# A change to a kernel

A Trainium2 kernel in raw Bass. Each change is traced through the code before it is run; then its result is given, and at the end why.

## The inputs

From the reference program:

~~~python
kernel_name = 'mk_decoder_postln_d2_seqx_r8_1e1409'
~~~

The reference program's inputs, by name, type and shape:

~~~text
x: float32 [32, 64, 256]
ctx_2048: float32 [32, 64, 256]
L0_attn_wq: float32 [2048, 256]
L0_attn_wk: float32 [512, 256]
L0_attn_wv: float32 [512, 256]
L0_attn_wo: float32 [256, 2048]
L0_xattn_w_in: float32 [192, 64]
L0_xattn_b_in: float32 [192]
L0_xattn_w_out: float32 [64, 64]
L0_xattn_b_out: float32 [64]
L0_xattn_w_ct: float32 [64, 64]
L0_xattn_b_ct: float32 [64]
L0_ffn_gate_w: float32 [256, 8]
L0_ffn_up_w: float32 [256, 1024]
L0_ffn_down_w: float32 [1024, 256]
L0_ffn_expert_weight: float32 [256, 256]
L0_ffn_ln_gamma: float32 [256]
L0_ffn_ln_beta: float32 [256]
L1_attn_w_qkv: float32 [256, 8192]
L1_attn_w_z: float32 [256, 4096]
L1_attn_w_b: float32 [256, 32]
L1_attn_w_a: float32 [256, 32]
L1_attn_conv_w: float32 [8192, 4]
L1_attn_dt_bias: float32 [32]
L1_attn_a_log: float32 [32]
L1_attn_norm_w: float32 [128]
L1_attn_w_out: float32 [4096, 256]
L1_xattn_gamma: float32 []
L1_ffn_gate_w: float32 [64, 256]
L1_ffn_w_gate: float32 [64, 96, 256]
L1_ffn_w_up: float32 [64, 96, 256]
L1_ffn_w_down: float32 [64, 256, 96]
~~~

## The kernel

This version passes the check below. Parts that the changes do not touch are left out, as marked.

~~~python
import itertools
from contextlib import ExitStack
import concourse.bass as bass
import numpy as np
from concourse import mybir
F32 = mybir.dt.float32
BF16 = mybir.dt.bfloat16
ALU = mybir.AluOpType
ACT = mybir.ActivationFunctionType
AX = mybir.AxisListType
P = 128
D = 256
DC = D // P
# ... lines 14 to 18 left out
START = 1
# ... lines 20 to 27 left out
    def sb(self, name, shape, dt=F32):
        return self.ctx.enter_context(self.nc.sbuf_tensor(f"{self.stage}_{name}", shape, dt))
# ... lines 30 to 64 left out
def stage_lightning(nc, src, dst, A):
# ... lines 66 to 68 left out
    N = TS * P
# ... lines 70 to 78 left out
    LAG = 10
    with ExitStack() as ctx:
# ... lines 81 to 104 left out
        bank = [[m.ps(f"bank{u}{k}") for k in range(4)] for u in U]
# ... lines 106 to 134 left out
        with nc.Block() as block:
# ... lines 136 to 238 left out
            def _(act):
                with act.Fori(0, TURNS) as turn:
                    for k, u in steps:
# ... lines 242 to 244 left out
                        if k == 0:
                            act.copy(xT[u][:, :, :].rearrange("p c n -> p (c n)"), b[:, :]).then_inc(xT_ready[u], 1)
                        elif V0 <= k < S0:
                            act.copy(v[u][:, k - V0, :], b[:, :]).then_inc(v_ready[u], 1)
                        elif O0 <= k < Y0:
                            t, gp, s = (k - O0) // HKV, (k - O0) % HKV // 2, (k - O0) % 2
                            act.copy(oT[u][:, t, gp * 2 * G:(gp + 1) * 2 * G, s * SEQ:s * SEQ + SEQ],
                                     b[:, :].rearrange("p (h n) -> p h n", h=2 * G)).then_inc(o_ready[u], 1)
            @block.vector
            def _(dve):
                dve.wait_ge(turn_in, START + 32)
                half = P // 2
                with dve.Fori(0, TURNS) as turn:
                    for k, u in steps:
                        b = bank[u][k % 4]
                        if 1 <= k < V0:
# ... lines 261 to 265 left out
                            dve.tensor_tensor(c[0:half, :], b[half:P, :], sin[half:P, :], ALU.mult)
                            dve.tensor_tensor(c[half:P, :], b[0:half, :], sin[0:half, :], ALU.mult)\
# ... lines 268 to 300 left out
class Rows:
    K, E, CAP = 8, 64, 512
    BASE, RANKS = D, D + 4
    WIDTH = RANKS + E // 4
    TOP = 2 * E * CAP
# ... lines 306 to 310 left out
def fill_tables(sp, xbuf, ytok, blank, unit, sem):
    xrows = xbuf[bass.ds(unit * Rows.CAP, Rows.CAP), :].rearrange("(p b) w -> p b w", p=P)
    yrows = ytok[bass.ds(unit * (ROWS * Rows.K // Rows.E), ROWS * Rows.K // Rows.E), :].rearrange("(p b) d -> p b d", p=P)
    sp.dma_start(xrows, blank[:, :].unsqueeze(1).broadcast_to([P, Rows.CAP // P, Rows.WIDTH])).then_inc(sem, 16)
    sp.dma_start(yrows, blank[:, 0:D].unsqueeze(1).broadcast_to([P, ROWS * Rows.K // Rows.E // P, D])).then_inc(sem, 16)
def stage_banded(nc, src, ctxt, xc, ident, qd, kd, A, early_weights):
    H, DH, T, PARTS = 16, 8, D, 3
    QB, KB = T // P, T // P
    KW = P + P // 2
    FIRST = [i * (T - KW) for i in range(QB)]
    NEAR, FULL = PARTS * PARTS * DH, PARTS * PARTS * DH + PARTS
    SLOTS, RING, GROUP, LAG, FIRSTS = 4, 8, 4, 28, 4
# ... lines 323 to 326 left out
    def timeline():
        for g in range(plan["prepare"], UNITS + plan["store"] - H + 1):
            if 0 <= g < UNITS:
                yield "S", g
# ... lines 331 to 339 left out
    with ExitStack() as ctx:
# ... lines 341 to 350 left out
        band, band16 = m.sb("band", [P, QB * KW]), m.sb("band16", [P, QB * KW], BF16)
# ... lines 352 to 360 left out
        K = [m.sb(f"K{u}", [FULL, H, T], BF16) for u in range(SLOTS)]
        V = [m.sb(f"V{u}", [P, KB, H, 32]) for u in range(SLOTS)]
        top = [m.sb(f"top{u}", [P, QB, H]) for u in range(2)]
        toprest = [m.sb(f"toprest{u}", [P, QB, H]) for u in range(2)]
        toppart = [m.sb(f"toppart{u}", [P, QB, PARTS, H], BF16) for u in range(2)]
# ... lines 366 to 392 left out
        with nc.Block() as block:
            @block.sync
            def _(sp):
# ... lines 396 to 405 left out
                for what, t in timeline():
# ... lines 407 to 416 left out
                    elif what == "spread":
# ... lines 418 to 420 left out
                        for i in range(PARTS):
                            sp.wait_ge(split_step, START + t * SPLITS + min(2 * i + 1, SPLITS))
                            for half, scratch, rows in ((0, qd, (i,)), (1, kd, (i, i + PARTS) if i + 1 < PARTS else (i,))):
                                for row in rows:
                                    sp.dma_start(scratch[u, row * DH:row * DH + DH, :].rearrange("d (j c) -> j d c", c=T),
                                                 part[u][:, i, half, :]).then_inc(spread_in[u], 16)
# ... lines 427 to 445 left out
            def _(pe):
                pe.wait_ge(early_in, START + 16 * len(early))
                held = None
                for what, n in timeline():
# ... lines 450 to 467 left out
                    elif what == "S":
# ... lines 469 to 478 left out
                        pe.matmul(b[:, 0:QB * KW], ident16[:, :], band16[:, :], start=True, stop=False, skip_group_check=True)
                        for i in range(QB):
# ... lines 481 to 483 left out
                    elif what == "turn":
# ... lines 485 to 487 left out
                        for i in range(QB):
# ... lines 489 to 543 left out
            def _(act):
# ... lines 545 to 547 left out
                for what, n in timeline():
# ... lines 549 to 554 left out
                    elif what == "turn":
# ... lines 556 to 558 left out
                        act.copy(topT[n % 2][:, :], misc[0:PARTS * H, 0:T]).then_inc(topT_ready, 1)
# ... lines 560 to 564 left out
                    elif what == "unload":
                        act.wait_ge(out_filled, since(n * GROUP + GROUP))
                        act.wait_ge(sort_filled, since(n - 1))
                        act.copy(oraw[n % 2][:, :, :].rearrange("p a q -> p (a q)"), out[:, :]).then_inc(oraw_ready, 1)
# ... lines 569 to 575 left out
            def _(dve):
                dve.wait_ge(weights_in, START + 16 * len(loads))
                for what, n in timeline():
                    u = n % 2
                    if what == "S" and n % 2:
# ... lines 581 to 583 left out
                        dve.tensor_reduce(top[t % 2][:, :, j:j + 2].rearrange("p i j -> p j i"),
                                          near[n // 2 % 2][:, :].rearrange("p (a k) -> p a k", a=2)[:, :, 0:QB * KW]
                                          .rearrange("p a (i k) -> p a i k", i=QB),
# ... lines 587 to 663 left out
class Split:
    TILES, PARTS, DH, WIDTH = 2, 3, 8, D
    SHAPE = [P, PARTS, 2, D]
    @classmethod
    def spread(cls, sp, part, qd, kd, u, sem, done, landed):
        for i in range(cls.PARTS):
            sp.wait_ge(sem, START + done + i + 1)
            for half, scratch, copies in ((0, qd, (i,)), (1, kd, (i, i + cls.PARTS) if i + 1 < cls.PARTS else (i,))):
                for row in copies:
                    sp.dma_start(scratch[u, row * cls.DH:row * cls.DH + cls.DH, :].rearrange("d (j c) -> j d c", c=cls.WIDTH),
                                 part[:, i, half, :]).then_inc(landed, 16)
def stage_cross(nc, xc, qd, kd, rows, xbuf, early_weights, A):
    H, DH, T, PARTS = 16, 8, D, 3
    QB, KB = T // P, T // P
    NEAR, FULL = PARTS * PARTS * DH, PARTS * PARTS * DH + PARTS
    SLOTS, RING, GROUP, LAG, FIRSTS = 4, 8, 4, 32, 8
    UNITS, HELD = TILES * H, Split.TILES
    SCALE = float(np.float32(1.0) / np.sqrt(np.float32(DH)))
    E, CHOSEN = Rows.E, Rows.K
    TOP = Rows.TOP
    PAIR = range(2)
# ... lines 685 to 690 left out
    def timeline(plan, main=""):
        for g in range(min(0, *plan.values()), UNITS + max(plan.values()) + 1):
            if "S" in main and 0 <= g < UNITS:
                yield "S", g
# ... lines 695 to 706 left out
    with ExitStack() as ctx:
# ... lines 708 to 716 left out
        K = [m.sb(f"K{u}", [FULL, H, T], BF16) for u in range(SLOTS)]
        V = [m.sb(f"V{u}", [P, KB, H, 32]) for u in range(SLOTS)]
        top, toprest = ([m.sb(f"{n}{u}", [P, QB, H]) for u in PAIR] for n in ("top", "toprest"))
        toppart = [m.sb(f"toppart{u}", [P, QB, PARTS, H], BF16) for u in PAIR]
        topT = [m.sb(f"topT{u}", [PARTS * H, T], BF16) for u in PAIR]
        prob = [m.sb(f"prob{k_}", [P, KB, T]) for k_ in range(RING)]
        oraw, rden = [m.sb(f"oraw{u}", [P, 2, T]) for u in PAIR], [m.sb(f"rden{u}", [P, QB * H]) for u in PAIR]
# ... lines 724 to 728 left out
        expd, chance, left, mask, before, chosen, spot, address = (
            [m.sb(f"{n}{u}", [P, E]) for u in PAIR] for n in ("expd", "chance", "left", "mask", "before", "chosen", "spot", "address"))
# ... lines 731 to 757 left out
        with nc.Block() as block:
# ... lines 759 to 798 left out
            def _(pe):
# ... lines 800 to 805 left out
                for what, n in timeline(PE_PLAN, "SCV"):
                    if what == "S":
# ... lines 808 to 815 left out
                        for i in range(QB):
# ... lines 817 to 858 left out
                    elif what == "turn":
# ... lines 860 to 863 left out
                        for i in range(QB):
# ... lines 865 to 867 left out
                    elif what == "sort":
                        pe.wait_ge(oraw_ready, since(n + 1))
                        take((oT_ready, since(n + 1)))
                        for a in range(2):
                            for i in range(QB):
# ... lines 873 to 875 left out
                    elif what == "back":
                        pe.wait_ge(oT_ready, since(n + 1))
                        take((ln[n % 2].r, START + n // 2 + 1))
                        for i in range(QB):
# ... lines 880 to 897 left out
            def _(act):
                for what, n in timeline(ACT_PLAN, "C"):
# ... lines 900 to 905 left out
                    elif what.startswith("cast"):
# ... lines 907 to 914 left out
                        act.copy(part[u][:, i, :, :], rest[u][:, :, :] if i else xc[:, n, :, :]).then_inc(cast_ready, 1)
# ... lines 916 to 922 left out
                    elif what == "mid":
                        if n >= FLIPPED:
# ... lines 925 to 927 left out
                            act.copy(yT[t % 2][:, :, :].rearrange("p k r -> p (k r)"), misc[:, 0:T]).then_inc(yT_ready, 1)
                        if n < TILES:
# ... lines 930 to 933 left out
                            for b in range(2):
                                act.copy(V[n % SLOTS][:, :, :, :].rearrange("p i (a g b) e -> p b (i a) g e", a=2, b=2)[:, b, :, :, 16 * b:16 * b + DH],
                                         misc[:, T:2 * T].rearrange("p (k g b d) -> p b k g d", g=4, b=2, d=DH)[:, b, :, :, :]).then_inc(v_ready, 1)
                    elif what == "turn":
# ... lines 938 to 940 left out
                        act.copy(topT[u][:, :], misc[0:PARTS * H, 0:T]).then_inc(topT_ready, 1)
                    elif what == "unload":
                        act.wait_ge(out_filled, since(n * GROUP + GROUP))
                        act.wait_ge(sort_filled, since(n - 1))
                        act.copy(oraw[u][:, :, :].rearrange("p a q -> p (a q)"), out[:, :]).then_inc(oraw_ready, 1)
# ... lines 946 to 956 left out
            def _(dve):
                dve.wait_ge(weights_in, START + 16 * 2)
                for what, n in timeline(DVE_PLAN, "S"):
# ... lines 960 to 965 left out
                    if what == "S":
                        if u:
# ... lines 968 to 970 left out
                            dve.tensor_reduce(top[t % 2][:, :, j:j + 3:2].rearrange("p i j -> p j i"),
                                              near[n // 2 % 2][:, :].rearrange("p (a i k) -> p a i k", a=2, i=QB),
                                              AX.X, ALU.max, negate=True).then_inc(top_ready, 1)
                    elif what == "ratio":
# ... lines 975 to 979 left out
                        dve.tensor_tensor(oT[u][:, :].rearrange("p (h d) -> p h d", d=DH), by_head[:, :, 0:DH],
                                          rden[u][:, :].unsqueeze(2).broadcast_to([P, QB * H, DH]), ALU.mult).then_inc(oT_ready, 1)
# ... lines 982 to 1011 left out
                    elif what == "number":
# ... lines 1013 to 1017 left out
                        dve.scalar_tensor_tensor(out=chosen[u][:, :], in0=pos, scalar=float(Rows.CAP), in1=mask[u][:, :],
# ... lines 1019 to 1033 left out
            def _(pool):
# ... lines 1035 to 1052 left out
                for what, n in timeline(POOL_PLAN):
# ... lines 1054 to 1084 left out
                    elif what.startswith("send"):
# ... lines 1086 to 1089 left out
                        pool.indirect_dma_start(xbuf, bass.IndirectOffsetOnAxis(ap=to[u][:, k:k + 1], axis=0), rows.row[:, n, :], None,
                                                bounds_check=Rows.E * Rows.CAP - 1, oob_is_err=False).then_inc(scattered[u], 16)
def stage_moe(nc, xc, dst, qd, kd, xbuf, ytok, A):
    E, K, CAP = Rows.E, Rows.K, Rows.CAP
    QB = CAP // P
    WIDTH = Rows.WIDTH
    U32 = mybir.dt.uint32
    with ExitStack() as outer:
        m = Mem(nc, outer, "moe")
        rows = Rows(m)
        PAIRS = E // 2
        B = S = range(2)
        ident, rank = m.sb("ident", [P, P]), m.sb("rank", [P, K])
        weight = m.sb("share", [P, TILES, K])
        w = [m.sb(f"w{b}", [P, DC, 3, P]) for b in B]
        wd = [[m.sb(f"wd{b}{s}", [P, D]) for s in S] for b in B]
        consts_in, w_in, wd_in = m.sem("consts_in"), m.sems("w_in", 2), m.sems("wd_in", 2)
        def upper(sp, i):
            sp.dma_start(w[i % 2][:, :, :, :].rearrange("p c j f -> p (c j f)"), A["moe_w"][i * P:i * P + P, :]).then_inc(w_in[i % 2], 16)
        def lower(sp, i):
            for s in S:
                k = 2 * i + s
                sp.dma_start(wd[i % 2][s][:, :], A["moe_wd"][k * P:k * P + P, :]).then_inc(wd_in[i % 2], 16)
        def early_weights(sp):
            sp.dma_start(ident[:, :], A["ident"]).then_inc(consts_in, 16)
            sp.dma_start(rank[:, :], A["rank"]).then_inc(consts_in, 16)
            for i in range(2):
                upper(sp, i)
                lower(sp, i)
# ... lines 1119 to 1125 stand in the diff
            XG, Y, LOAD = QB * WIDTH, QB * D, K * D
            arena = m.sb("arena", [P, 2 * (INPUTS * XG + RESULTS * Y)])
            def cut(first, length, inner):
                return arena[:, first:first + length].rearrange("p (b w) -> p b w", w=inner)
            xg = [[cut((2 * b + s) * XG, XG, WIDTH) for s in S] for b in range(INPUTS)]
            y = [[cut(2 * INPUTS * XG + (2 * b + s) * Y, Y, D) for s in S] for b in range(RESULTS)]
            spare = m.sb("spare", [P, K, D])
            yg = [cut(u * LOAD, LOAD, D) for u in range(SLOTS - 1)] + [spare[:, :, :]]
            part, out = ([m.sb(f"{n}{u}", [P, D]) for u in range(RING)] for n in ("part", "out"))
            diag = [m.sb(f"diag{u}", [P, TURNED, P]) for u in range(RING)]
            power, eps = m.sb("power", [P, 1]), m.sb("eps", [P, 1])
            waiter, var, rstd, shift = ([m.sb(f"{n}{u}", [P, 1]) for u in range(RING)] for n in ("waiter", "var", "rstd", "shift"))
            st, mv = [m.sb(f"st{u}", [P, 6]) for u in range(RING)], [m.sb(f"mv{u}", [P, 2]) for u in range(RING)]
# ... lines 1139 to 1145 stand in the diff
            UP = (slice(0, SEQ), slice(SEQ, P))
            GATE = (((slice(0, 64), slice(0, 64)), (slice(64, 96), slice(96, 128))), ((slice(64, 128), slice(64, 128)), (slice(0, 32), slice(32, 64))))
            LATE = (slice(96, 128), slice(32, 64))
            EMPTY = (slice(64, 96), slice(0, 32))
            blank = m.sem("blank")
            x_in, sent = [m.sems(f"x_in{b}", 2) for b in range(INPUTS)], [m.sems(f"sent{b}", 2, 0) for b in range(RESULTS)]
            x_filled, g_filled, y_filled, u_filled = m.sems("x_filled", 2), m.sems("g_filled", 2), m.sems("y_filled", 2), m.sem("u_filled")
            x0_ready, x1_ready, cur_ready = m.sems("x0_ready", 2), m.sems("x1_ready", 2), m.sems("cur_ready", 2)
            g_ready, late_ready, h_ready, y_ready, y_free = (m.sems(n, 2) for n in ("g_ready", "late_ready", "h_ready", "y_ready", "y_free"))
# ... lines 1155 to 1159 left out
            with nc.Block() as block:
                @block.sync
                def _(sp):
                    def inputs(i, s):
                        k = 2 * i + s
                        slots = xbuf[k * CAP:k * CAP + CAP, :].rearrange("(p b) w -> p b w", p=P)
                        sp.dma_start(xg[i % INPUTS][s][:, :, :], slots).then_inc(x_in[i % INPUTS][s], 16)
                    for i in range(INPUTS):
                        for s in S:
                            inputs(i, s)
                    for i in range(PAIRS):
                        if 0 < i < PAIRS - 1:
                            sp.wait_ge(u_filled, START + i)
                            upper(sp, i + 1)
                        if i + INPUTS < PAIRS:
                            for s in S:
                                sp.wait_ge(cur_ready[s], START + i + 1)
                                sp.wait_ge(x_filled[s], START + i + 1)
                                inputs(i + INPUTS, s)
                        if 0 < i < PAIRS - 1:
                            for s in S:
                                sp.wait_ge(y_filled[s], START + i)
                            lower(sp, i + 1)
                    for b in range(RESULTS):
                        for s in S:
                            sp.wait_ge(sent[b][s], len(range(b, PAIRS, RESULTS)) * QB * 16)
# ... lines 1186 to 1195 left out
                            sp.wait_ge(ln[u].out, START + (t - 2) // RING + 1)
                            sp.dma_start(dst[(t - 2) * P:(t - 1) * P, :], out[u][:, :]).then_inc(stored[u], 16)
                    for u in range(RING):
                        sp.wait_ge(stored[u], START + len(range(u, TILES, RING)) * 16)
                @block.tensor
# ... lines 1201 to 1212 stand in the diff
                    for i in range(PAIRS):
                        pe.wait_ge(w_in[i % 2], START + i // 2 * 16 + 16)
                        for s in S:
                            pe.wait_ge(x0_ready[s], START + i + 1)
                            pe.wait_ge(x1_ready[s], START + i + 1)
                            if i:
                                pe.wait_ge(h_ready[s], START + i)
                                pe.wait_ge(late_ready[s], START + i)
# ... lines 1221 to 1245 stand in the diff
                        pe.wait_ge(diag_ready, START + t + 1)
                        if t < RING:
                            pe.wait_ge(y_ready[u // 2], START + PAIRS)
                        else:
                            pe.wait_ge(ln[u].r, START + t // RING)
# ... lines 1251 to 1253 left out
                        last.then_inc(sum_filled, 1)
                @block.scalar
                def _(act):
                    def half(i, s):
                        act.wait_ge(x_filled[s], START + i + 1)
# ... lines 1259 to 1264 stand in the diff
                        for s in S:
                            act.wait_ge(g_filled[s], START + i + 1)
                            if i:
                                act.wait_ge(h_ready[s], START + i)
                                act.wait_ge(late_ready[s], START + i)
# ... lines 1270 to 1285 stand in the diff
                            act.wait_ge(sum_filled, START + t - RING + 1)
                        for k in range(TURNED):
                            last = act.mul(diag[t % RING][:, k, :], ident[:, :], weight[:, t, SCALED + k:SCALED + k + 1])
                        last.then_inc(diag_ready, 1)
                    for t in range(RING):
                        diagonals(t)
# ... lines 1292 to 1300 left out
                def _(dve):
                    def half(i, s):
                        dve.wait_ge(x_filled[s], START + i + 1)
                        if i >= 2:
                            dve.wait_ge(u_filled, START + i - 1)
                        dve.tensor_copy(xgT[i % 2][s][:, 0, :], pxy[s][0][:, :]).then_inc(x0_ready[s], 1)
                        if i >= AHEAD:
                            dve.wait_ge(y_free[s], START + i - AHEAD + 1)
# ... lines 1309 to 1332 stand in the diff
                                dve.wait_ge(consts_in, START + 32)
                            ranks = rows.ranks(rows.row[:, t:t + 1, :])[:, :, 4 * Rows.RANKS:4 * Rows.RANKS + E]
                            dve.tensor_tensor(same[:, :, :], ranks.broadcast_to([P, K, E]), rank[:, :].unsqueeze(2).broadcast_to([P, K, E]),
                                              ALU.is_equal).then_inc(same_ready, 1)
                            dve.wait_ge(same_ready, done + 1)
                            dve.tensor_tensor(same_w[:, :, :], same[:, :, :], rows.weight[:, t:t + 1, :].broadcast_to([P, K, E]), ALU.mult)\
# ... lines 1339 to 1342 left out
                    for first in range(0, TILES, 2):
# ... lines 1344 to 1355 left out
                        for t in tiles:
# ... lines 1357 to 1359 left out
                            dve.tensor_tensor(part[u][:, :], part[u][:, :], pxy[u // 2][u % 2][:, 0:D], ALU.add).then_inc(ln[u].r, 1)
# ... lines 1361 to 1364 left out
                def _(pool):
                    pool.memset(power[:, :], -0.5)
                    pool.memset(eps[:, :], LN_EPS).then_inc(norm_consts, 1)
                    for i in range(PAIRS):
                        for s in S:
                            pool.wait_ge(y_ready[s], START + i + 1)
                            pool.wait_ge(cur_ready[s], START + i + 1)
                            for b in range(QB):
                                pool.indirect_dma_start(ytok, bass.IndirectOffsetOnAxis(ap=cur[i % AHEAD][s][:, b:b + 1], axis=0), y[i % RESULTS][s][:, b, :], None,
                                                        bounds_check=ROWS * K - 1, oob_is_err=False).then_inc(sent[i % RESULTS][s], 16)
                            back = 2 * i + s - 3
                            if back >= 0:
                                j, r = back // 2, back % 2
                                pool.wait_ge(sent[j % RESULTS][r], (j // RESULTS + 1) * QB * 16)
                                pool.sem_inc(y_free[r], 1)
# ... lines 1380 to 1403 left out
def stage_delta(nc, xc, state, weights, weights_held, scan, xbuf, ytok, qd, kd, A):
    NK, NV, DH, KS = 16, 32, P, 4
    REP = NV // NK
    TS = 4
    N = TS * P
    UNITS = ROWS // N
    S = N // SEQ
    PAIRS = REP * TS
# ... lines 1412 to 1414 left out
    with ExitStack() as outer:
# ... lines 1416 to 1420 left out
        with ExitStack() as ctx:
            m = Mem(nc, ctx, "mlp")
            I, E, RING = 1024, 8, 4
            IC, PAIR, HALF = I // P, range(2), TS // 2
# ... lines 1425 to 1430 left out
            turned = [m.sb(f"turned{u}", [P, DC, N]) for u in PAIR]
# ... lines 1432 to 1448 left out
            rl_ready, h_ready, xb_ready, centred_ready = (m.sem(n) for n in ("rl_ready", "h_ready", "xb_ready", "centred_ready"))
            ln = [NormSems(m, j) for j in PAIR]
            y_filled, yT_ready, xT_ready, ab_filled, ab_ready = (
                m.sem(n) for n in ("y_filled", "yT_ready", "xT_ready", "ab_filled", "ab_ready"))
# ... lines 1453 to 1493 left out
            with nc.Block() as block:
# ... lines 1495 to 1506 left out
                def _(pe):
                    for event in order():
# ... lines 1509 to 1517 left out
                        elif what == "mix":
                            pe.wait_ge(turned_ready, START + s * DC + DC)
                            for c in range(DC):
                                last = pe.matmul(b[:, 0:D + E], turned[u][:, c, i * P:i * P + P], wm[:, c, :], start=c == 0, stop=c == DC - 1)
                            last.then_inc(filled, 1)
                        elif what == "up":
                            pe.wait_ge(up_in, START + 16)
                            for c in range(DC):
                                last = pe.matmul(b[:, :], wup[:, c, i * P:i * P + P], turned[u][:, c, :], start=c == 0, stop=c == DC - 1)
                            last.then_inc(filled, 1)
                        elif what == "down":
                            pe.wait_ge(down_in, START + 16)
                            pe.wait_ge(h_ready, START + s * IC + IC)
# ... lines 1531 to 1533 left out
                        elif what == "flip":
# ... lines 1535 to 1540 left out
                            last.then_inc(y_filled, 1)
# ... lines 1542 to 1560 left out
                def _(act):
                    by_side = gT[:, :].rearrange("h (s t i) -> h t s i", s=2, i=SEQ)
                    act.wait_ge(consts, START + 1)
                    for event in order():
# ... lines 1565 to 1568 left out
                        if what == "turn":
                            act.wait_ge(filled, full(event))
                            act.copy(turned[u][:, i, :], b[:, :]).then_inc(turned_ready, 1)
# ... lines 1572 to 1576 left out
                        elif what == "up":
                            act.wait_ge(filled, full(event))
                            act.wait_ge(h_ready, START + max(s * IC + i - 1, 0))
                            act.activation(rl[i % 2][:, :], b[:, :], ACT.Relu).then_inc(rl_ready, 1)
                        elif what == "flip":
                            act.wait_ge(y_filled, START + s * 2 + i + 1)
                            act.wait_ge(ab_filled, START + max(s * 2 + i - 1, 0))
                            act.wait_ge(xT_ready, START + max(s * 2 + i - 1, 0))
                            for c in range(DC):
                                last = act.copy(yT[i][:, c, :].rearrange("p (b v i) -> p v b i", b=2, v=2),
# ... lines 1587 to 1597 left out
                        elif what == "sum":
                            act.wait_ge(filled, full(event))
                            act.copy(by_side[:, s * TS:s * TS + TS, :, :], b[0:NV, :].rearrange("h (t s i) -> h t s i", s=2, i=SEQ)).then_inc(gT_ready, 1)
# ... lines 1601 to 1664 left out
                def _(pool):
# ... lines 1666 to 1674 left out
                    for event in order():
# ... lines 1676 to 1682 left out
                        elif what == "up":
# ... lines 1684 to 1686 left out
                            pool.tensor_tensor(h[:, i, :], rl[i % 2][:, :], rl[i % 2][:, :], ALU.mult).then_inc(h_ready, 1)
# ... lines 1688 to 1698 left out
        with ExitStack() as ctx:
            m = Mem(nc, ctx, "head")
            J = range(2)
# ... lines 1702 to 1706 left out
            after = m.sb("after", [P, SEQ])
# ... lines 1708 to 1726 left out
            mT, less, half = m.sb("mT", [P, PAIRS, SEQ]), m.sb("less", [P, PAIRS, SEQ]), m.sb("half", [P, 2])
            plus = [m.sb(f"plus{j}", [P, PAIRS, SEQ]) for j in J]
            minus = [m.sb(f"minus{j}", [P, PAIRS, P], BF16) for j in J]
            att = [m.sb(f"att{j}", [P, PAIRS, SEQ]) for j in J]
            inverse = [m.sb(f"inverse{j}", [P, PAIRS, SEQ], BF16) for j in J]
            V = [m.sb(f"V{j}", [P, 2, REP, TS // 2, DH]) for j in J]
            V16 = [m.sb(f"V16{j}", [P, 2, REP, TS // 2, DH], BF16) for j in J]
            Ti, Tt, Xs = (m.sb(n, [P, PAIRS, SEQ], BF16) for n in ("Ti", "Tt", "Xs"))
            U = m.sb("U", [P, 2, REP, TS // 2, DH])
            rest = m.sb("rest", [P, 2, REP, TS // 2, DH], BF16)
            og, ogT = m.sb("og", [P, 2, PAIRS // 2, DH]), m.sb("ogT", [P, 2, PAIRS // 2, P])
            oss, oms, omse, orms, rr = (m.sb(n, [P, 2, PAIRS // 2]) for n in ("oss", "oms", "omse", "orms", "rr"))
# ... lines 1739 to 1741 left out
            blank = m.sb("blank", [P, Rows.WIDTH])
# ... lines 1743 to 1786 left out
            LAG = {what: lag for words in ORDER.values() for what, lag in words}
# ... lines 1788 to 1802 left out
            y_filled, summed = unit_sems("y_filled", J), unit_sems("summed", J)
# ... lines 1804 to 1813 left out
            def stage(turn, n, name, half):
                return at(turn, n, 2 * len(STAGES), 2 * STAGES.index(name) + half + 1)
# ... lines 1816 to 1818 left out
            AHEAD = max(LAG.values())
            opening = {engine: plan(engine, range(-AHEAD, 0), first=0) for engine in ORDER}
# ... lines 1821 to 1837 left out
            with nc.Block() as block:
                @block.sync
                def _(sp):
# ... lines 1841 to 1854 left out
                    def steps(turn, events, last, first=False):
                        for what, n, win in events:
                            j, head = n % 2, turn + n // UNITS
                            if what == "fill":
                                fill_tables(sp, xbuf, ytok, blank, turn * UNITS + n, tables_filled)
# ... lines 1860 to 1914 left out
                def _(pe):
                    def pair_products(bank, left, right):
                        for p in range(PAIRS):
                            for side in sides():
                                last = pe.matmul(bank[side, p * SEQ:p * SEQ + SEQ], left[side, p, :], right[side, p, :], start=True, stop=True)
# ... lines 1920 to 1929 left out
                    def steps(turn, events, last_head, first=False):
                        for what, n, win in events:
# ... lines 1932 to 1985 left out
                            elif what[0] == "X":
# ... lines 1987 to 1994 left out
                                for p in range(PAIRS):
# ... lines 1996 to 1998 left out
                            elif what == "TT0":
                                pe.wait_ge(x_ready, at(turn, n, LEVELS, 1))
                                pe.sem_inc(seen, 1)
                                for p in range(PAIRS):
                                    for side in sides():
                                        last = pe.matmul(btt[side, p * SEQ:p * SEQ + SEQ], Ti[side, p, :], eye16[side, :], start=True, stop=True)
# ... lines 2005 to 2022 left out
                            elif what in ("OT0", "OT1"):
                                v = int(what[2])
                                pe.wait_ge(og_ready[v], at(turn, n))
                                for block in range(PAIRS // 2):
# ... lines 2027 to 2061 left out
                            elif what in ("Y0", "Y1"):
# ... lines 2063 to 2075 left out
                                last.then_inc(y_filled[f], 1)
# ... lines 2077 to 2081 left out
                def _(act):
                    def cast(i):
                        for t in SPLIT:
                            if i:
                                act.wait_ge(sub_ready[t], START + i)
                            act.copy(bits[t][:, i, :, :], left[t] if i else xc[:, t, :, :]).then_inc(cast_ready[t], 1)
                    def steps(turn, events, final=False):
                        for what, n, win in events:
# ... lines 2090 to 2133 left out
                            elif what in ("tic1", "tic2", "tic3", "tic4"):
                                act.wait_ge(t_filled, at(turn, n, LEVELS - 2, int(what[3])))
                                act.copy(Ti[:, :, :].rearrange("p q i -> p (q i)"), bt[:, :]).then_inc(t_ready, 1)
                            elif what in ("ttc0", "ttc1", "ttc2", "ttc3", "ttc4"):
                                act.wait_ge(tt_filled, at(turn, n, LEVELS, int(what[3]) + 1))
                                act.copy(Tt[:, :, :].rearrange("p q i -> p (q i)"), btt[:, :]).then_inc(tt_ready, 1)
# ... lines 2140 to 2145 left out
                            elif what == "invc":
                                act.wait_ge(tt_filled, at(turn, n, LEVELS, LEVELS))
                                act.wait_ge(u_filled, stage(turn, n - 2, "C1", 1))
                                for v in range(2):
                                    last = act.copy(inverse[j][:, :, :].rearrange("p (h k v) i -> p v (h k) i", k=TS // 2, v=2)[:, v, :, :],
                                                    (btt, bx)[v][:, 0:PAIRS // 2 * SEQ].rearrange("p (q i) -> p q i", i=SEQ))
# ... lines 2152 to 2154 left out
                            elif what in ("uc0a", "uc0b", "uc1a", "uc1b"):
                                b = int(what[3] == "b")
                                act.wait_ge(u_filled, stage(turn, n, "C0" if what[2] == "1" else "U0", b))
                                act.copy(U[:, b, :, :, :].rearrange("p h k e -> p (h k e)"), bu[b][:, :]).then_inc(u_ready, 1)
                            elif what in ("sqO0", "sqO1"):
# ... lines 2160 to 2162 left out
                                for block in range(PAIRS // 2):
# ... lines 2164 to 2166 left out
                            elif what in ("ogc0", "ogc1"):
                                v = int(what[3])
                                act.wait_ge(ogT_filled[v], at(turn, n))
                                act.wait_ge(y_filled[1], at(turn, n - 1))
                                act.copy(ogT[:, v, :, :].rearrange("p q i -> p (q i)"), bu[v][:, :]).then_inc(ogT_ready[v], 1)
                            elif what == "W":
                                if n % UNITS == 0:
                                    act.wait_ge(wo_in, START + head * 16 + 16)
                                    act.wait_ge(y_filled[1], at(turn, n - 1))
# ... lines 2176 to 2182 left out
                def _(dve):
# ... lines 2184 to 2195 left out
                    def steps(turn, events, final=False):
                        for what, n, win in events:
# ... lines 2198 to 2247 left out
                            elif what in ("xm0", "xm1", "xm2", "xm3", "xm4", "xm5"):
                                a = int(what[2])
                                dve.wait_ge(x_filled, at(turn, n, LEVELS, a + 1))
                                dve.tensor_tensor((Ti if a == 0 else Xs)[:, :, :], bx[:, :].rearrange("p (q i) -> p q i", i=SEQ),
                                                  join[:, a, :].unsqueeze(1).broadcast_to([P, PAIRS, SEQ]), ALU.mult).then_inc(x_ready, 1)
# ... lines 2253 to 2263 left out
                            elif what in ("og0", "og1"):
# ... lines 2265 to 2268 left out
                                for block in range(PAIRS // 2):
# ... lines 2270 to 2274 left out
                            elif what in ("acc0", "acc1"):
                                f = int(what[3])
                                dve.wait_ge(y_filled[f], at(turn, n))
# ... lines 2278 to 2293 left out
                    for s, side in enumerate(sides()):
                        for other in range(2):
                            cleared_last = dve.memset(half[side, other:other + 1], float(s == other))
# ... lines 2297 to 2306 left out
                def _(pool):
# ... lines 2308 to 2313 left out
                    def steps(turn, events, final=False):
                        for what, n, win in events:
# ... lines 2316 to 2354 left out
                            elif what == "Fs":
                                pool.wait_ge(F_ready, at(turn, n))
                                pool.wait_ge(mT_ready, at(turn, n - 1))
                                pool.tensor_tensor(Fs[:, :, :, :].rearrange("p h t i -> p (h t) i"), F[:, :, :, :].rearrange("p h t i -> p (h t) i"),
                                                   after[:, :].unsqueeze(1).broadcast_to([P, PAIRS, SEQ]), ALU.mult).then_inc(Fs_ready, 1)
# ... lines 2360 to 2379 left out
                            elif what == "less":
                                pool.wait_ge(mT_ready, at(turn, n))
                                pool.tensor_tensor(less[:, :, :], eye[:, :].unsqueeze(1).broadcast_to([P, PAIRS, SEQ]), mT[:, :, :], ALU.subtract)\
                                    .then_inc(less_ready, 1)
                            elif what == "minus":
                                pool.wait_ge(less_ready, at(turn, n))
                                pool.wait_ge(x_filled, at(turn, n - 2, LEVELS))
                                pool.tensor_tensor(minus[j][:, :, :].rearrange("p q (s i) -> p q s i", s=2),
                                                   less[:, :, :].unsqueeze(2).broadcast_to([P, PAIRS, 2, SEQ]),
                                                   half[:, :].unsqueeze(1).unsqueeze(3).broadcast_to([P, PAIRS, 2, SEQ]), ALU.mult).then_inc(minus_ready, 1)
                            elif what == "plus":
                                pool.wait_ge(mT_ready, at(turn, n))
                                pool.wait_ge(u_filled, stage(turn, n - 2, "R1", 1))
                                pool.tensor_tensor(plus[j][:, :, :], eye[:, :].unsqueeze(1).broadcast_to([P, PAIRS, SEQ]), mT[:, :, :], ALU.add)\
# ... lines 2394 to 2420 left out
                    pool.memset(blank[:, Rows.BASE + 1:Rows.WIDTH], 0.0).then_inc(blanked, 1)
# ... lines 2422 to 2448 left out
    c["after"] = np.tile((i[None, :] > i[:, None]).astype(np.float32), (2, 1))
# ... lines 2450 to 2459 left out
def layout(a):
# ... lines 2461 to 2474 left out
    wg, wu, wd = a["L1_ffn_w_gate"], a["L1_ffn_w_up"], a["L1_ffn_w_down"].transpose(0, 2, 1)
# ... lines 2476 to 2527 left out
~~~

## The check

Each version is built for the chip and then run in the instruction-level simulator with its race detector on. The run must end, and the outputs must be finite and agree with the reference within bounds. A version can fail by a data race, a semaphore race, a deadlock, NaN or inf, wrong values, a read of memory that it has not written, or a refusal by the build. The simulator fills memory that was never written with NaN and refuses most reads of bytes that still belong to an earlier tile. The race detector takes semaphore waits and drains, with what follows from them, as order. Queue order serves between TensorE's matmuls and transposes, except in the row-tile case below; on another engine it does not order a compute instruction's write after an earlier compute instruction's read, whatever the distance. It also counts as data races, when nothing orders them, two engines on one PSUM bank and 32-partition quadrant, reads included; two matmuls from different row tiles of one tiling mode into one bank and quadrant; and two Pool instructions in which different Q7 cores both read or both write the same 16 partitions, the cores being counted from each operand's start partition. A wait on an engine's compute instruction covers its earlier compute instructions. Most reads of SBUF or PSUM bytes last written under another tensor's name are refused, padding included.

## Change 1, to the kernel above

~~~diff
--- before.py
+++ after.py
@@ -1119,7 +1119,7 @@
         stage_cross(nc, xc, qd, kd, rows, xbuf, early_weights, A)
         with ExitStack() as ctx:
             m = Mem(nc, ctx, "exp")
-            AHEAD, INPUTS, RESULTS = 4, 3, 3
+            AHEAD, INPUTS, RESULTS = 5, 3, 3
             cur = [[m.sb(f"cur{a}{s}", [P, QB], U32) for s in S] for a in range(AHEAD)]
             SLOTS, RING, SCALED = 7, 4, 2
             TURNED = K - SCALED
@@ -1139,7 +1139,7 @@
             results = ytok.rearrange("(p t k) d -> p t k d", p=P, k=K)
             xgT = [[m.sb(f"xgT{b}{s}", [P, DC, CAP]) for s in S] for b in B]
             act_g = [m.sb(f"act_g{s}", [P, CAP]) for s in S]
-            h = [m.sb(f"h{s}", [P, CAP]) for s in S]
+            h = [[m.sb(f"h{b}{s}", [P, CAP]) for s in S] for b in B]
             same, same_w = m.sb("same", [P, K, E]), m.sb("same_w", [P, K, E])
             pgu, pu = [m.ps(f"pgu{s}") for s in S], m.ps("pu")
             pxy = [[m.ps(f"pxy{s}{c}") for c in range(DC)] for s in S]
@@ -1201,12 +1201,27 @@
                 def _(pe):
                     def turn_over(i, s):
                         pe.wait_ge(x_in[i % INPUTS][s], START + i // INPUTS * 16 + 16)
-                        if i >= 2:
-                            pe.wait_ge(y_ready[s], START + i - 1)
+                        if i >= 3:
+                            pe.wait_ge(y_ready[s], START + i - 2)
+                        elif i:
+                            pe.wait_ge(x0_ready[s], START + i)
+                            pe.wait_ge(x1_ready[s], START + i)
                         for c in range(DC):
                             for b in range(QB):
                                 last = pe.transpose(pxy[s][c][:, b * P:b * P + P], xg[i % INPUTS][s][:, b, c * P:c * P + P], ident[:, :])
                         last.then_inc(x_filled[s], 1)
+                    def results_of(i, s):
+                        pe.wait_ge(h_ready[s], START + i + 1)
+                        pe.wait_ge(late_ready[s], START + i + 1)
+                        if i + 2 < PAIRS:
+                            pe.wait_ge(x0_ready[s], START + i + 3)
+                            pe.wait_ge(x1_ready[s], START + i + 3)
+                        else:
+                            pe.wait_ge(y_ready[s], START + i)
+                        for b in range(QB):
+                            last = pe.matmul(pxy[s][b // 2][:, b % 2 * D:b % 2 * D + D], h[i % 2][s][:, b * P:b * P + P], wd[i % 2][s][:, :],
+                                             start=True, stop=True)
+                        last.then_inc(y_filled[s], 1)
                     pe.wait_ge(consts_in, START + 32)
                     for s in S:
                         turn_over(0, s)
@@ -1221,25 +1236,21 @@
                             for c in range(DC):
                                 last = pe.matmul(pgu[s][:, :], w[i % 2][:, c, s, :], xgT[i % 2][s][:, c, :], start=c == 0, stop=c == DC - 1)
                             last.then_inc(g_filled[s], 1)
-                        if i + 1 < PAIRS:
-                            for s in S:
-                                turn_over(i + 1, s)
+                            if s == 0 and i + 1 < PAIRS:
+                                for side in S:
+                                    turn_over(i + 1, side)
                         for c in range(DC):
                             for s in S:
                                 last = pe.matmul(pu[UP[s], :], w[i % 2][:, c, 2, UP[s]], xgT[i % 2][s][:, c, :], start=c == 0, stop=c == DC - 1,
                                                  skip_group_check=True)
                         last.then_inc(u_filled, 1)
-                        pe.wait_ge(wd_in[i % 2], START + i // 2 * 32 + 32)
-                        for s in S:
-                            pe.wait_ge(h_ready[s], START + i + 1)
-                            pe.wait_ge(late_ready[s], START + i + 1)
-                            if i + 1 < PAIRS:
-                                pe.wait_ge(x0_ready[s], START + i + 2)
-                                pe.wait_ge(x1_ready[s], START + i + 2)
-                            for b in range(QB):
-                                last = pe.matmul(pxy[s][b // 2][:, b % 2 * D:b % 2 * D + D], h[s][:, b * P:b * P + P], wd[i % 2][s][:, :],
-                                                 start=True, stop=True)
-                            last.then_inc(y_filled[s], 1)
+                        if i:
+                            pe.wait_ge(wd_in[(i - 1) % 2], START + (i - 1) // 2 * 32 + 32)
+                            for s in S:
+                                results_of(i - 1, s)
+                    pe.wait_ge(wd_in[(PAIRS - 1) % 2], START + (PAIRS - 1) // 2 * 32 + 32)
+                    for s in S:
+                        results_of(PAIRS - 1, s)
                     for t in range(TILES):
                         u = t % RING
                         total = pxy[u // 2][u % 2]
@@ -1259,6 +1270,13 @@
                         if i >= 2:
                             act.wait_ge(u_filled, START + i - 1)
                         act.copy(xgT[i % 2][s][:, 1, :], pxy[s][1][:, :]).then_inc(x1_ready[s], 1)
+                    def take_out(i, s):
+                        act.wait_ge(y_filled[s], START + i + 1)
+                        if i >= RESULTS:
+                            act.wait_ge(y_free[s], START + i - RESULTS + 1)
+                        for c in range(DC):
+                            last = act.copy(y[i % RESULTS][s][:, 2 * c:2 * c + 2, :].rearrange("p b d -> p (b d)"), pxy[s][c][:, :])
+                        last.then_inc(y_ready[s], 1)
                     for s in S:
                         half(0, s)
                     for i in range(PAIRS):
@@ -1270,16 +1288,13 @@
                             for source, target in GATE[s]:
                                 last = act.activation(act_g[s][target, :], pgu[s][source, :], ACT.Silu)
                             last.then_inc(g_ready[s], 1)
-                        if i + 1 < PAIRS:
+                            if i + 1 < PAIRS:
+                                half(i + 1, s)
+                        if i:
                             for s in S:
-                                half(i + 1, s)
-                        for s in S:
-                            act.wait_ge(y_filled[s], START + i + 1)
-                            if i >= RESULTS:
-                                act.wait_ge(y_free[s], START + i - RESULTS + 1)
-                            for c in range(DC):
-                                last = act.copy(y[i % RESULTS][s][:, 2 * c:2 * c + 2, :].rearrange("p b d -> p (b d)"), pxy[s][c][:, :])
-                            last.then_inc(y_ready[s], 1)
+                                take_out(i - 1, s)
+                    for s in S:
+                        take_out(PAIRS - 1, s)
                     def diagonals(t):
                         act.wait_ge(weight_ready, START + t + 1)
                         if t >= RING:
@@ -1309,24 +1324,24 @@
                         mine = slice(4 * Rows.RANKS + 2 * i + s, 4 * Rows.RANKS + 2 * i + s + 1)
                         dve.tensor_tensor(cur[i % AHEAD][s][:, :].unsqueeze(2), xg[i % INPUTS][s][:, :, Rows.BASE:Rows.BASE + 1],
                                           rows.ranks(xg[i % INPUTS][s][:, :, :])[:, :, mine], ALU.add).then_inc(cur_ready[s], 1)
-                    for s in S:
-                        dve.memset(h[s][EMPTY[s], :], 0.0).then_inc(blank, 1)
+                    for b in B:
+                        for s in S:
+                            dve.memset(h[b][s][EMPTY[s], :], 0.0).then_inc(blank, 1)
                     for s in S:
                         half(0, s)
                     for i in range(PAIRS):
                         for s in S:
                             dve.wait_ge(g_ready[s], START + i + 1)
-                            if i:
-                                dve.wait_ge(y_filled[s], START + i)
+                            if i >= 2:
+                                dve.wait_ge(y_filled[s], START + i - 1)
                             else:
-                                dve.wait_ge(blank, START + 2)
-                            dve.tensor_tensor(h[s][LATE[s], :], pgu[s][LATE[s], :], act_g[s][LATE[s], :], ALU.mult).then_inc(late_ready[s], 1)
-                        if i + 1 < PAIRS:
-                            for s in S:
+                                dve.wait_ge(blank, START + 4)
+                            dve.tensor_tensor(h[i % 2][s][LATE[s], :], pgu[s][LATE[s], :], act_g[s][LATE[s], :], ALU.mult).then_inc(late_ready[s], 1)
+                            if i + 1 < PAIRS:
                                 half(i + 1, s)
                         for s in S:
                             dve.wait_ge(u_filled, START + i + 1)
-                            dve.tensor_tensor(h[s][UP[s], :], pu[UP[s], :], act_g[s][UP[s], :], ALU.mult).then_inc(h_ready[s], 1)
+                            dve.tensor_tensor(h[i % 2][s][UP[s], :], pu[UP[s], :], act_g[s][UP[s], :], ALU.mult).then_inc(h_ready[s], 1)
                         if i % 2:
                             t, done = i // 2, START + i // 2
                             if t == 0:
~~~

### Trace

1. Hunks in order.
 - `AHEAD` 4→5: one more pair of `cur` tiles, and the `y_free` threshold in the DVE `half`.
 - `h` becomes `h[b][s]`: two more [128, 512] fp32 tiles.
 - PE `turn_over` gets new guards on the `pxy` banks; a new `results_of` holds the down matmuls.
 - PE main loop: `turn_over(i + 1)` moves between the two gate matmul groups, and the down matmuls run one pair late, with a tail.
 - ACT: new `take_out`, one pair late; `half(i + 1, s)` moves inside the `s` loop.
 - DVE: four memsets of `h`, `blank` 2→4, `y_filled` guard one pair later, `half` inside the `s` loop, `h[i % 2]` as target.

2. Space and names. `h` grows by 2×2048 = 4096 bytes per partition, `cur` by 2×16. The large printed tiles are arena 51072 B (2×(3×1104+3×1024) floats), xgT 16384, diag 12288, spare 8192, part and out 8192, h 8192, w 6144, wd 4096, act_g 4096, same and same_w 4096: near 120 KiB. `xc` and the router rows are not fully printed, so no total can be formed; growth is small. PSUM is unchanged: pgu 2, pu 1, pxy 4, seven banks.

3. Are all bytes of the new `h` written before the matmul reads them? For s=0, `UP` is 0:64 (SEQ taken as 64, matching `half = P // 2` use and the 64-wide gate slices), `LATE` 96:128, `EMPTY` 64:96; for s=1, 64:128, 32:64, 0:32. Each covers 128 partitions. `EMPTY` is cleared in all four tiles, and DVE at i=0 waits `blank` START+4, the exact count, before `late_ready`. PE waits `late_ready` and `h_ready` for the same pair. Covered, under the right names.

4. `pxy` banks, start. `turn_over(0)` has no guard and no earlier user. `turn_over(1)`, in PE iteration 0, waits `x0_ready`, `x1_ready` ≥ START+1: `half(0)` has read both banks. `turn_over(2)`, iteration 1, waits START+2: `half(1)` read. `results_of(0)` then runs at the end of iteration 1 and waits START+3: `half(2)` read. `turn_over(3)`, iteration 2, waits `y_ready` ≥ START+1: `take_out(0)` read.

5. `pxy`, middle i=10. `turn_over(11)` waits `y_ready` ≥ START+9, hence `take_out(8)`; the previous writer was `results_of(8)` at the end of iteration 9. `results_of(9)` waits `x0/x1_ready` ≥ START+12, which is `half(11)`. DVE and ACT read different banks of `pxy[s]` in `half`, so the PSUM collision rule of the Trainium skill (bank by quadrant, reads included) is not met.

6. `pxy`, end. Could the last two calls, which lack the x0 wait, overwrite unread transposes? `turn_over(PAIRS-1)` is in iteration PAIRS-2. At that iteration's end `results_of(PAIRS-3)` has PAIRS-3+2 < PAIRS and waits `x0_ready` ≥ START+PAIRS, so `half(PAIRS-1)` is done and PE has passed it. `results_of(PAIRS-2)` waits `y_ready` ≥ START+PAIRS-2 (`take_out(PAIRS-3)`); `results_of(PAIRS-1)` waits START+PAIRS-1 (`take_out(PAIRS-2)`). The closing tile sums wait `y_ready` START+PAIRS. No gap.

7. `h` reuse. DVE at pair i≥2 waits `y_filled[s]` ≥ START+i-1, i.e. `results_of(i-2)`, the last reader of `h[i % 2][s]`. The `UP` write follows that wait on the same engine.

8. `xgT`, `pgu`, `pu`, `act_g`. `half(i+1)` waits `u_filled` ≥ START+i, so pair i-1's up matmuls and, before them on PE, its gate matmuls are finished with `xgT[(i+1) % 2]`. The gate matmul of pair i still waits `h_ready` and `late_ready` ≥ START+i for each s, both before the up matmul, which frees `pgu` and `pu`. The Silu keeps the same two waits for `act_g`, and DVE reads `pgu` only after `g_ready`.

9. Weights. SP at i waits `u_filled` ≥ START+i before loading `w[(i+1) % 2]`: pair i-1 is done. `lower(i+1)` waits `y_filled` ≥ START+i on both sides: `results_of(i-1)`, the last reader of that `wd`. PE had already met its `wd_in` wait for pair i-1, and waits for 32 per pair, the full count of two DMAs. One pair's transfers at a time raise each semaphore, so no threshold can be met by a mixture.

10. Does SP deadlock with late results? At SP i, `y_filled` ≥ START+i needs PE iteration i to end: that needs `w` of pair i (SP i-1) and inputs of i+1 (SP i-2 or the prologue), and `wd` of i-1 (SP i-2). All were issued earlier. `inputs(i+3)` needs `cur_ready` and `x_filled` of pair i, available in iteration i-1.

11. PE/ACT/DVE cycles. PE i: gate 0, turn 0 and 1 of i+1, gate 1, up, results i-1. ACT i: gate 0, half 0, gate 1, half 1, take_out i-1. DVE i: late 0, half 0, late 1, half 1, then `u_filled` START+i+1. ACT's half 0 waits only for a turn that PE issues before gate 1; `u_filled` START+i belongs to the earlier iteration. PE's results wait `half(i+1)`, which neither engine holds behind results i-1. No cycle there.

12. `cur` and `y_free`. DVE `half(i+1)` waits `y_free` ≥ START+i-3, pair i-4. For side 1, pool gives it at 2i'+s' = 2(i-4)+4, pair i-2 side 0, after `y_ready[0]` ≥ START+i-1: `take_out(i-2)`, ACT iteration i-1, needing `results_of(i-2)` and thus `half(i)`. Earlier than the waiter. With i=4: `half(5)` waits one free, pair 0, pool at pair 2. `cur` slot (i+1)%5 was last used by pair i-4, the freed one. `take_out(i-1)` waits `y_free` START+i-3, also pair i-4, the previous holder of `y[(i-1) % 3]`; pool's need is `take_out(i-2)`, earlier on ACT. Last trip: pair PAIRS-4, within pool's final `back` of 2·PAIRS-4.

13. `xg` reload still waits `x_filled` and `cur_ready`, its two readers. The arena reuse by `yg` sits in left-out lines; SP reaches it after the full counts of `sent`, whose scatters pool issues after `y_ready` and `cur_ready` of every pair, which imply the last transposes and the last reads of `xg` for `cur`.

14. Weighing. No failure was reached. The riskiest access is `results_of(PAIRS-2)` over `pxy` without the x0 wait, closed by `results_of(PAIRS-3)` waiting `x0_ready` START+PAIRS. The remaining doubt is the 4 KiB of SBUF and the unseen tail. The forecast is a pass.

Verdict before the run: it passes the check (chance of passing: 90 in 100).

### Result

The version passed the check.

## Why change 1 passed

A near version failed with a data race:

~~~text
PsumBankConflict: PSUM bank conflict (core 0): PE WRITE(exp_pxy00) and the earlier Activation READ(exp_pxy00) both use PSUM bank 3, partitions 0-31, and nothing orders them: the earlier instruction is Activation instruction #4027 and engine PE is only synchronized with Activation instructions through #4026.
Prior Instruction I-24369 : ACT TensorCopy wait:S[exp_y_free0]>=28 out=[dt.float32@exp_arena_set+10720:[[12768, 128], [1, 512]]] in=[dt.float32@exp_pxy00_set:[[512, 128], [1, 512]]] 
[cut]
~~~

From that version to this one:

~~~diff
--- before.py
+++ after.py
@@ -1214,7 +1214,9 @@
                         pe.wait_ge(h_ready[s], START + i + 1)
                         pe.wait_ge(late_ready[s], START + i + 1)
-                        turned = min(i + 2, PAIRS - 1)
-                        pe.wait_ge(x0_ready[s], START + turned + 1)
-                        pe.wait_ge(x1_ready[s], START + turned + 1)
+                        if i + 2 < PAIRS:
+                            pe.wait_ge(x0_ready[s], START + i + 3)
+                            pe.wait_ge(x1_ready[s], START + i + 3)
+                        else:
+                            pe.wait_ge(y_ready[s], START + i)
                         for b in range(QB):
                             last = pe.matmul(pxy[s][b // 2][:, b % 2 * D:b % 2 * D + D], h[i % 2][s][:, b * P:b * P + P], wd[i % 2][s][:, :],
~~~

The weak place is the last two calls of `results_of`. Each overwrites the `pxy` banks that the previous call filled, so the previous `take_out` must have read them.

Up to call PAIRS-3 this order comes through `turn_over(i + 2)`, which PE issues first: its `pe.wait_ge(y_ready[s], START + i - 2)` then asks for START+i, which is `take_out(i - 1)`. Beside `h_ready` and `late_ready`, `results_of` itself then only waits for `x0_ready` and `x1_ready` of that turn.

For i = PAIRS-2 and PAIRS-1 no turn follows. There `pe.wait_ge(y_ready[s], START + i)` supplies the order.

The near version had `turned = min(i + 2, PAIRS - 1)`, which in both calls repeats an `x0_ready`/`x1_ready` wait already met in call PAIRS-3.

The message fits. The ACT copy's `exp_y_free0>=28` gives i-RESULTS+1 = 27 with START 1, so i = 29. Its output offset 10720 = 6624 + 4×1024 is `y[2][0]`, and 29 % 3 = 2. With PAIRS = 32 this is `take_out(29, 0)`, so the PE write is likely `results_of(30, 0)`, which names the same bank.

The rule, two engines on one bank and 32-partition quadrant with nothing ordering them, comes from the message, and the Trainium skill's PSUM page agrees. The last call, `results_of(31)` against `take_out(30)`, had the same gap; not run separately.

On a chip. No chip run of this version is shown, and a pass in the simulator leaves that open.

The trace in hindsight. The forecast was right. Step 6 decided it: it gives `results_of(PAIRS-2)` the `y_ready` ≥ START+PAIRS-2 wait for `take_out(PAIRS-3)`, and the last call START+PAIRS-1, exactly the order the near version lacked. Step 14 names the same write but cites only the `x0_ready` closing, which covers the transposes; the `take_out` read is closed by `y_ready`. Step 3 took SEQ as 64 with its definition left out, and step 13 leaned on left-out gather lines. The pass settles the open doubts about SBUF space and the unseen tail for the build and simulator only.

To carry over. When a consumer stage is moved one trip later in a software pipeline, check the last trips separately: a bank reuse that was ordered through the next trip's producer needs its own wait on the reader once no producer follows, unless another wait already covers that read.
